# A change to a kernel

A Trainium2 kernel in Tile. Each change is traced through the code before it is run; then its result is given, and at the end why.

## The kernel

This version passes the check below.

~~~python
from contextlib import ExitStack
import concourse.bass as bass
import concourse.tile as tile
from concourse import mybir
from concourse._compat import with_exitstack
from concourse.masks import make_identity
F32 = mybir.dt.float32
I32 = mybir.dt.int32
AF = mybir.ActivationFunctionType
ALU = mybir.AluOpType
AX = mybir.AxisListType
P = 128
D = 256
NC_ = D // P
NH = 16
DH = D // NH
HB = P // DH
HID = 512
NM = HID // P
NE = 8
NG = 2
EPG = NE // NG
BB = 2
EPS = 1e-5
MASKED = -1.0e30
ALL_MASKED = -1.0e29
@with_exitstack
def kernel_body(
    ctx: ExitStack,
    tc: tile.TileContext,
    x: bass.AP,
    kv: bass.AP,
    kvT: bass.AP,
    mask: bass.AP,
    g_xattn: bass.AP,
    g_ffn: bass.AP,
    wT: bass.AP,
    b_o: bass.AP,
    w_inT: bass.AP,
    w1T: bass.AP,
    w_outT: bass.AP,
    w2T: bass.AP,
    wrT: bass.AP,
    b_r: bass.AP,
    out: bass.AP,
):
    nc = tc.nc
    NBLK, SK = kv.shape[0], kv.shape[1]
    TB = x.shape[0] // NBLK
    NT = TB // P
    QT = NT // BB
    VW = DH + 1
    NR = NG + NE
    cpool = ctx.enter_context(tc.tile_pool(name="const", bufs=1))
    p1 = ctx.enter_context(tc.tile_pool(name="p1", bufs=1))
    p2 = ctx.enter_context(tc.tile_pool(name="p2", bufs=2))
    p3 = ctx.enter_context(tc.tile_pool(name="p3", bufs=3))
    p4 = ctx.enter_context(tc.tile_pool(name="p4", bufs=4))
    ps_sc = ctx.enter_context(tc.tile_pool(name="ps_sc", bufs=1, space=bass.MemoryType.PSUM))
    ps_t = ctx.enter_context(tc.tile_pool(name="ps_t", bufs=2, space=bass.MemoryType.PSUM))
    ps_mm = ctx.enter_context(tc.tile_pool(name="ps_mm", bufs=4, space=bass.MemoryType.PSUM))
    x_v = x.rearrange("(n t p) d -> n p t d", p=P, t=NT)
    out_v = out.rearrange("(n p) d -> n p d", p=P)
    def load(i):
        s = {"i": i}
        s["x"] = p2.tile([P, NT, D], F32, tag="x", name=f"x_{i}")
        nc.sync.dma_start(s["x"], x_v[i])
        s["kT"] = p2.tile([P, BB, NC_, SK], F32, tag="kT", name=f"kT_{i}")
        nc.sync.dma_start(s["kT"], kvT[i])
        s["v"] = p2.tile([SK, BB, D], F32, tag="v", name=f"v_{i}")
        nc.sync.dma_start(s["v"], kv[i])
        s["mi"] = p2.tile([P, BB, SK], I32, tag="mi", name=f"mi_{i}")
        nc.sync.dma_start(s["mi"], mask[i].partition_broadcast(P))
        return s
    first = load(0)
    tgx = cpool.tile([P, 1], F32, tag="tgx", name="tgx")
    tgf = cpool.tile([P, 1], F32, tag="tgf", name="tgf")
    bo = cpool.tile([P, D], F32, tag="bo", name="bo")
    rb = cpool.tile([P, NR], F32, tag="rb", name="rb")
    wo_sb = cpool.tile([P, NC_, D], F32, tag="wo_sb", name="wo_sb")
    wr_sb = cpool.tile([P, NC_, NR], F32, tag="wr_sb", name="wr_sb")
    win_sb = cpool.tile([P, NC_, 2 * HID], F32, tag="win_sb", name="win_sb")
    w1_sb = cpool.tile([P, NC_, 2 * HID], F32, tag="w1_sb", name="w1_sb")
    wout_sb = cpool.tile([P, NM, D], F32, tag="wout_sb", name="wout_sb")
    w2_sb = cpool.tile([P, NM, NE * D], F32, tag="w2_sb", name="w2_sb")
    nc.scalar.dma_start(tgx, g_xattn.partition_broadcast(P))
    nc.scalar.dma_start(tgf, g_ffn.partition_broadcast(P))
    nc.scalar.dma_start(bo, b_o.partition_broadcast(P))
    nc.scalar.dma_start(rb, b_r.partition_broadcast(P))
    nc.scalar.dma_start(wo_sb, wT.rearrange("(c p) o -> p c o", p=P))
    nc.scalar.dma_start(wr_sb, wrT.rearrange("(c p) o -> p c o", p=P))
    nc.scalar.dma_start(win_sb, w_inT.rearrange("(c p) f -> p c f", p=P))
    nc.scalar.dma_start(w1_sb, w1T.rearrange("(c p) f -> p c f", p=P))
    nc.scalar.dma_start(wout_sb, w_outT.rearrange("(m p) o -> p m o", p=P))
    for m in range(NM):
        nc.scalar.dma_start(w2_sb[:, m, :], w2T[m * P : (m + 1) * P, :])
    ident = cpool.tile([P, P], F32, tag="ident", name="ident")
    make_identity(nc, ident)
    nhalf = cpool.tile([P, NT], F32, tag="nhalf", name="nhalf")
    nc.gpsimd.memset(nhalf, -0.5)
    hmask = cpool.tile([P, HB], F32, tag="hmask", name="hmask")
    nc.gpsimd.memset(hmask, 1.0)
    nc.gpsimd.affine_select(
        out=hmask, in_=hmask, compare_op=ALU.is_ge, fill=0.0,
        base=0, pattern=[[-DH, HB]], channel_multiplier=1,
    )
    nc.gpsimd.affine_select(
        out=hmask, in_=hmask, compare_op=ALU.is_ge, fill=0.0,
        base=DH - 1, pattern=[[DH, HB]], channel_multiplier=-1,
    )
    cmask = cpool.tile([P, QT, SK], F32, tag="cmask", name="cmask")
    nc.gpsimd.memset(cmask, 0.0)
    nc.gpsimd.affine_select(
        out=cmask, in_=cmask, compare_op=ALU.is_ge, fill=MASKED,
        base=0, pattern=[[P, QT], [-1, SK]], channel_multiplier=1,
    )
    low = cpool.tile([P, EPG, EPG], F32, tag="low", name="low")
    nc.gpsimd.memset(low, 1.0)
    nc.gpsimd.affine_select(
        out=low, in_=low, compare_op=ALU.is_gt, fill=0.0,
        base=0, pattern=[[1, EPG], [-1, EPG]], channel_multiplier=0,
    )
    nc.scalar.activation(tgx, tgx, AF.Tanh)
    nc.scalar.activation(tgf, tgf, AF.Tanh)
    nc.vector.tensor_scalar_mul(bo, bo, tgx)
    def stats(st, src, t):
        bn = p3.tile([P, 6], F32, tag="bn", name="bn")
        nc.vector.bn_stats(bn, src)
        nc.vector.bn_aggr(st[:, t, :], bn)
    def rstd_of(st, name):
        ve = p2.tile([P, NT], F32, tag="ve", name=f"ve_{name}")
        nc.vector.tensor_scalar_add(ve, st[:, :, 1], EPS)
        rs = p2.tile([P, NT], F32, tag="rs", name=f"rs_{name}")
        nc.gpsimd.tensor_tensor(rs, ve, nhalf, ALU.pow)
        return rs
    def norm_transpose(src, st, rs, dst, t):
        xn = p2.tile([P, D], F32, tag="xn", name="xn")
        nc.vector.tensor_scalar(
            xn, src, st[:, t, 0:1], rs[:, t : t + 1], ALU.subtract, ALU.mult
        )
        pt = ps_t.tile([P, 512], F32, tag="ps_t", name="pt")
        for c in range(NC_):
            nc.tensor.transpose(pt[:, c * P : (c + 1) * P], xn[:, c * P : (c + 1) * P], ident)
        nc.scalar.copy(
            dst[:, :, t * P : (t + 1) * P], pt[:, :D].rearrange("p (c q) -> p c q", c=NC_)
        )
    def pre(s):
        i = s["i"]
        s["kbd"] = []
        s["va"] = []
        for b in range(BB):
            kbd = p3.tile([P, NC_, HB, SK], F32, tag="kbd", name=f"kbd_{i}_{b}")
            for c in range(NC_):
                nc.gpsimd.tensor_tensor(
                    kbd[:, c],
                    s["kT"][:, b, c, :].unsqueeze(1).to_broadcast([P, HB, SK]),
                    hmask.unsqueeze(2).to_broadcast([P, HB, SK]),
                    ALU.mult,
                )
            s["kbd"].append(kbd)
            va = p4.tile([SK, NH, VW], F32, tag="va", name=f"va_{i}_{b}")
            nc.gpsimd.memset(va[:, :, DH:VW], 1.0)
            nc.gpsimd.tensor_copy(
                va[:, :, 0:DH], s["v"][:, b, :].rearrange("k (h d) -> k h d", d=DH)
            )
            s["va"].append(va)
        pad = p1.tile([P, BB, SK], F32, tag="pad", name=f"pad_{i}")
        nc.vector.tensor_scalar(pad, s["mi"], 1.0, MASKED, ALU.is_equal, ALU.mult)
        s["mb"] = p2.tile([P, BB, QT, SK], F32, tag="mb", name=f"mb_{i}")
        for b in range(BB):
            nc.vector.tensor_tensor(
                s["mb"][:, b], cmask, pad[:, b].unsqueeze(1).to_broadcast([P, QT, SK]), ALU.add
            )
        st = p2.tile([P, NT, 2], F32, tag="st", name=f"st_{i}")
        for t in range(NT):
            stats(st, s["x"][:, t, :], t)
        rs = rstd_of(st, f"a{i}")
        s["x1"] = p2.tile([P, NT, D], F32, tag="x1", name=f"x1_{i}")
        s["st2"] = p2.tile([P, NT, 2], F32, tag="st2", name=f"st2_{i}")
        s["qT"] = p1.tile([P, NC_, TB], F32, tag="qT", name=f"qT_{i}")
        for t in range(NT):
            yield
            norm_transpose(s["x"][:, t, :], st, rs, s["qT"], t)
        nc.gpsimd.tensor_tensor(
            s["x"], s["x"], bo.unsqueeze(1).to_broadcast([P, NT, D]), ALU.add
        )
        yield
    def scores(s, t, c):
        i, b, qt = s["i"], t // QT, t % QT
        HG = HB // 2
        sc = ps_sc.tile([P, 2, 512], F32, tag="sc", name=f"sc_{i}_{t}_{c}")
        for g in range(2):
            nc.tensor.matmul(
                sc[:, g, : HG * SK],
                lhsT=s["qT"][:, c, t * P : (t + 1) * P],
                rhs=s["kbd"][b][:, c, g * HG : (g + 1) * HG, :].rearrange("p h k -> p (h k)"),
                start=True,
                stop=True,
            )
        pr = p4.tile([P, HB, SK], F32, tag="pr", name=f"pr_{i}_{t}_{c}")
        nc.vector.tensor_tensor(
            pr.rearrange("p (g h) k -> p g h k", g=2),
            sc[:, :, : HG * SK].rearrange("p g (h k) -> p g h k", k=SK),
            s["mb"][:, b, qt, :].unsqueeze(1).unsqueeze(1).to_broadcast([P, 2, HG, SK]),
            ALU.add,
        )
        if c == 0:
            s["mx", t] = p3.tile([P, NC_, HB], F32, tag="mx", name=f"mx_{i}_{t}")
        mx = s["mx", t][:, c, :]
        nc.vector.tensor_reduce(mx, pr, AX.X, ALU.max)
        nc.vector.tensor_tensor(
            pr, pr, mx.unsqueeze(2).to_broadcast([P, HB, SK]), ALU.subtract
        )
        nc.scalar.activation(pr, pr, AF.Exp, scale=DH**-0.5)
        s["pr", t, c] = pr
    def transposed(s, t, c):
        i = s["i"]
        pr = s.pop(("pr", t, c))
        aT = p3.tile([SK, HB, P], F32, tag="aT", name=f"aT_{i}_{t}_{c}")
        HG = HB // 2
        for g in range(2):
            pt = ps_t.tile([P, 512], F32, tag="ps_t", name=f"ptr_{i}_{t}_{c}_{g}")
            for j in range(HG):
                nc.tensor.transpose(pt[:SK, j * P : (j + 1) * P], pr[:, g * HG + j, :], ident)
            dst = aT[:, g * HG : (g + 1) * HG, :].rearrange("k h q -> k (h q)")
            if g == 0:
                nc.scalar.copy(dst, pt[:SK, :])
            else:
                nc.vector.tensor_copy(dst, pt[:SK, :])
        s["aT", t, c] = aT
    def weighted(s, t):
        i, b = s["i"], t // QT
        av = ps_t.tile([P, 512], F32, tag="ps_t", name=f"av_{i}_{t}")
        for h in range(NH):
            nc.tensor.matmul(
                av[:, h * VW : (h + 1) * VW],
                lhsT=s["aT", t, h // HB][:, h % HB, :],
                rhs=s["va"][b][:, h, :],
                start=True,
                stop=True,
            )
        avv = av[:, : NH * VW].rearrange("p (h v) -> p h v", v=VW)
        mx = s["mx", t].rearrange("p c h -> p (c h)")
        rc = p3.tile([P, NH], F32, tag="rc", name=f"rc_{i}_{t}")
        nc.vector.scalar_tensor_tensor(rc, mx, ALL_MASKED, avv[:, :, DH], ALU.is_gt, ALU.mult)
        nc.vector.reciprocal(rc, rc)
        nc.vector.scalar_tensor_tensor(rc, mx, ALL_MASKED, rc, ALU.is_gt, ALU.mult)
        o = p2.tile([P, NH, DH], F32, tag="o", name=f"o_{i}_{t}")
        nc.vector.tensor_tensor(
            o, avv[:, :, 0:DH], rc.unsqueeze(2).to_broadcast([P, NH, DH]), ALU.mult
        )
        s["o", t] = o
    def o_transposed(s, t):
        i = s["i"]
        of = s.pop(("o", t)).rearrange("p h d -> p (h d)")
        pt = ps_t.tile([P, 512], F32, tag="ps_t", name=f"pot_{i}_{t}")
        for c in range(NC_):
            nc.tensor.transpose(pt[:, c * P : (c + 1) * P], of[:, c * P : (c + 1) * P], ident)
        oT = p2.tile([P, D], F32, tag="oT", name=f"oT_{i}_{t}")
        nc.scalar.copy(oT, pt[:, :D])
        s["oT", t] = oT
    def o_proj(s, t):
        i = s["i"]
        oT = s.pop(("oT", t))
        po = ps_t.tile([P, 512], F32, tag="ps_t", name=f"po_{i}_{t}")
        for c in range(NC_):
            nc.tensor.matmul(
                po[:, :D],
                lhsT=oT[:, c * P : (c + 1) * P],
                rhs=wo_sb[:, c, :],
                start=(c == 0),
                stop=(c == NC_ - 1),
            )
        x1 = s["x1"][:, t, :]
        nc.vector.scalar_tensor_tensor(
            x1, po[:, :D], tgx, s["x"][:, t, :], ALU.mult, ALU.add
        )
        stats(s["st2"], x1, t)
    def attend(s):
        for t in range(NT + 1):
            if t < NT:
                scores(s, t, 0)
                yield
            if t > 0:
                weighted(s, t - 1)
                yield
            if t < NT:
                scores(s, t, 1)
                yield
            if t > 0:
                o_transposed(s, t - 1)
                yield
            if t < NT:
                transposed(s, t, 0)
                yield
            if t > 0:
                o_proj(s, t - 1)
                yield
            if t < NT:
                transposed(s, t, 1)
                yield
    def route(s):
        i = s["i"]
        rs = rstd_of(s["st2"], f"f{i}")
        s["xT"] = p1.tile([P, NC_, TB], F32, tag="xT", name=f"xT_{i}")
        for t in range(NT):
            norm_transpose(s["x1"][:, t, :], s["st2"], rs, s["xT"], t)
            yield
        pl = ps_t.tile([P, 512], F32, tag="ps_t", name=f"pl_{i}")
        for t in range(NT):
            for c in range(NC_):
                nc.tensor.matmul(
                    pl[:, t * NR : (t + 1) * NR],
                    lhsT=s["xT"][:, c, t * P : (t + 1) * P],
                    rhs=wr_sb[:, c, :],
                    start=(c == 0),
                    stop=(c == NC_ - 1),
                )
        def small(tag, *shape):
            return p2.tile([P, NT, *shape], F32, tag=tag, name=f"{tag}_{i}")
        V = nc.vector
        lg = small("lg", NR)
        V.tensor_tensor(
            lg,
            pl[:, : NT * NR].rearrange("p (t r) -> p t r", r=NR),
            rb.unsqueeze(1).to_broadcast([P, NT, NR]),
            ALU.add,
        )
        gm = small("gm", 1)
        V.tensor_tensor(gm, lg[:, :, 0:1], lg[:, :, 1:2], ALU.max)
        ge = small("ge", NG)
        V.tensor_tensor(ge, lg[:, :, 0:NG], gm.to_broadcast([P, NT, NG]), ALU.subtract)
        nc.scalar.activation(ge, ge, AF.Exp)
        gs = small("gs", 1)
        V.tensor_tensor(gs, ge[:, :, 0:1], ge[:, :, 1:2], ALU.add)
        sel = small("sel", NG)
        V.tensor_tensor(sel[:, :, 0:1], lg[:, :, 0:1], lg[:, :, 1:2], ALU.is_ge)
        V.tensor_tensor(sel[:, :, 1:2], lg[:, :, 1:2], lg[:, :, 0:1], ALU.is_gt)
        el = small("el", EPG)
        eh = small("eh", EPG)
        V.tensor_tensor(
            el, lg[:, :, NG : NG + EPG], sel[:, :, 0:1].to_broadcast([P, NT, EPG]), ALU.mult
        )
        V.tensor_tensor(
            eh, lg[:, :, NG + EPG : NR], sel[:, :, 1:2].to_broadcast([P, NT, EPG]), ALU.mult
        )
        V.tensor_tensor(el, el, eh, ALU.add)
        em = small("em", 1)
        V.tensor_reduce(em, el, AX.X, ALU.max)
        ex = small("ex", EPG)
        V.tensor_tensor(ex, el, em.to_broadcast([P, NT, EPG]), ALU.subtract)
        nc.scalar.activation(ex, ex, AF.Exp)
        es = small("es", 1)
        V.tensor_reduce(es, ex, AX.X, ALU.add)
        q4 = [P, NT, EPG, EPG]
        ek = el.unsqueeze(2).to_broadcast(q4)
        ej = el.unsqueeze(3).to_broadcast(q4)
        gt = small("gt", EPG, EPG)
        eq = small("eq", EPG, EPG)
        V.tensor_tensor(gt, ek, ej, ALU.is_gt)
        V.tensor_tensor(eq, ek, ej, ALU.is_equal)
        V.tensor_tensor(eq, eq, low.unsqueeze(1).to_broadcast(q4), ALU.mult)
        V.tensor_tensor(gt, gt, eq, ALU.add)
        ahead = small("ahead", EPG)
        V.tensor_reduce(ahead, gt, AX.X, ALU.add)
        V.scalar_tensor_tensor(ex, ahead, 1.5, ex, ALU.is_lt, ALU.mult)
        V.tensor_tensor(es, es, gs, ALU.mult)
        V.reciprocal(es, es)
        V.tensor_scalar_mul(es, es, tgf)
        V.tensor_tensor(ex, ex, es.to_broadcast([P, NT, EPG]), ALU.mult)
        s["w"] = small("w", NG, EPG)
        for g in range(NG):
            V.tensor_tensor(
                s["w"][:, :, g, :],
                ex,
                sel[:, :, g : g + 1].to_broadcast([P, NT, EPG]),
                ALU.mult,
            )
        yield
    def attention(s):
        yield from attend(s)
        yield from route(s)
    def hidden(s):
        i = s["i"]
        s["g"] = p1.tile([P, NM, TB], F32, tag="gT", name=f"gT_{i}")
        s["h"] = p1.tile([P, NM, TB], F32, tag="hT", name=f"hT_{i}")
        for w, dst in ((win_sb, s["g"]), (w1_sb, s["h"])):
            for m in range(NM):
                ab = []
                for half in range(2):
                    ph = ps_mm.tile([P, 512], F32, tag="ps_mm", name=f"ph_{i}_{m}_{half}")
                    f0 = half * HID + m * P
                    for c in range(NC_):
                        nc.tensor.matmul(
                            ph[:, :TB],
                            lhsT=w[:, c, f0 : f0 + P],
                            rhs=s["xT"][:, c, :],
                            start=(c == 0),
                            stop=(c == NC_ - 1),
                        )
                    ab.append(ph)
                sa = p2.tile([P, TB], F32, tag="sa", name=f"sa_{i}_{m}")
                nc.scalar.activation(sa, ab[0][:, :TB], AF.Silu)
                nc.vector.tensor_tensor(dst[:, m, :], sa, ab[1][:, :TB], ALU.mult)
                yield
    def experts(s):
        i = s["i"]
        for t in range(NT):
            acc = p2.tile([P, D], F32, tag="acc", name=f"acc_{i}_{t}")
            py = ps_mm.tile([P, 512], F32, tag="ps_mm", name=f"pys_{i}_{t}")
            for m in range(NM):
                nc.tensor.matmul(
                    py[:, :D],
                    lhsT=s["g"][:, m, t * P : (t + 1) * P],
                    rhs=wout_sb[:, m, :],
                    start=(m == 0),
                    stop=(m == NM - 1),
                )
            nc.vector.scalar_tensor_tensor(
                acc, py[:, :D], tgf, s["x1"][:, t, :], ALU.mult, ALU.add
            )
            yield
            for e in range(0, NE, 2):
                py = ps_mm.tile([P, 512], F32, tag="ps_mm", name=f"py_{i}_{t}_{e}")
                for m in range(NM):
                    nc.tensor.matmul(
                        py,
                        lhsT=s["h"][:, m, t * P : (t + 1) * P],
                        rhs=w2_sb[:, m, e * D : (e + 2) * D],
                        start=(m == 0),
                        stop=(m == NM - 1),
                    )
                for k in range(2):
                    g, j = divmod(e + k, EPG)
                    nc.vector.scalar_tensor_tensor(
                        acc,
                        py[:, k * D : (k + 1) * D],
                        s["w"][:, t, g, j : j + 1],
                        acc,
                        ALU.mult,
                        ALU.add,
                    )
                if e + 2 == NE:
                    nc.sync.dma_start(out_v[i * NT + t], acc)
                yield
    def run(main, n_main, side, n_side):
        done = 0
        for k, _ in enumerate(main):
            while side is not None and done * n_main < (k + 1) * n_side:
                if next(side, "end") == "end":
                    side = None
                done += 1
        for _ in side or ():
            pass
    n_pre, n_att, n_exp, n_hid = NT + 1, 7 * NT + NT + 1, NT * (1 + NE // 2), 2 * NM
    cur = first
    for _ in pre(cur):
        pass
    for _ in attention(cur):
        pass
    for i in range(NBLK):
        nxt = load(i + 1) if i + 1 < NBLK else None
        run(hidden(cur), n_hid, pre(nxt) if nxt else None, n_pre + 1)
        run(experts(cur), n_exp, attention(nxt) if nxt else None, n_att + 4)
        cur = nxt
def kernel(
    x, ctx_1024, mask_BxS2_if0, g_xattn, g_ffn, L0_xattn_W, L0_xattn_b, L0_ffn_w_in,
    L0_ffn_w_out, L0_ffn_w1, L0_ffn_w2, L0_ffn_wg, L0_ffn_we, L0_ffn_gb, L0_ffn_eb,
):
    import numpy as np
    import concourse.bacc as bacc
    from concourse.bass_utils import run_bass_kernel_spmd
    x, ctx = np.asarray(x), np.asarray(ctx_1024)
    w2 = np.asarray(L0_ffn_w2)
    B, SQ, _ = x.shape
    SK = ctx.shape[1]
    NBLK = B // BB
    grouped = ctx.reshape(NBLK, BB, SK, D)
    ins = {
        "x": x.reshape(B * SQ, D),
        "kv": grouped.transpose(0, 2, 1, 3),
        "kvT": grouped.reshape(NBLK, BB, SK, NC_, P).transpose(0, 4, 1, 3, 2),
        "mask": np.asarray(mask_BxS2_if0).reshape(NBLK, BB, SK),
        "g_xattn": np.asarray(g_xattn),
        "g_ffn": np.asarray(g_ffn),
        "wT": np.asarray(L0_xattn_W).T,
        "b_o": np.asarray(L0_xattn_b),
        "w_inT": np.asarray(L0_ffn_w_in).T,
        "w1T": np.asarray(L0_ffn_w1).T,
        "w_outT": np.asarray(L0_ffn_w_out).T,
        "w2T": w2.transpose(2, 0, 1).reshape(w2.shape[2], -1),
        "wrT": np.concatenate([np.asarray(L0_ffn_wg), np.asarray(L0_ffn_we)]).T,
        "b_r": np.concatenate([np.asarray(L0_ffn_gb), np.asarray(L0_ffn_eb)]),
    }
    nc = bacc.Bacc("TRN2", target_bir_lowering=False, num_devices=1)
    arrays, args = {}, []
    for name, a in ins.items():
        a = np.ascontiguousarray(a)
        arrays[f"in_{name}"] = a
        args.append(
            nc.dram_tensor(f"in_{name}", a.shape, mybir.dt.from_np(a.dtype), kind="ExternalInput").ap()
        )
    res = nc.dram_tensor("out_0", (B * SQ, D), F32, kind="ExternalOutput").ap()
    with tile.TileContext(nc) as tc:
        kernel_body(tc, *args, res)
    r = run_bass_kernel_spmd(nc, [arrays], core_ids=[0])
    return r.results[0]["out_0"].reshape(B, SQ, D)
~~~

## The check

Each version is built for the chip and then run in the instruction-level simulator with its race detector on. The run must end, and the outputs must be finite and agree with the reference within bounds. A version can fail by a data race, a semaphore race, a deadlock, NaN or inf, wrong values, a read of memory that it has not written, or a refusal by the build. The simulator fills memory that was never written with NaN and refuses most reads of bytes that still belong to an earlier tile. Tile gives a tile its slot at its first write; tiles of one tag take their slots in the order in which the code first writes them, while other ready work may be reordered; a deadlock over slots is found when the kernel is built.

## Change 1, to the kernel above

~~~diff
--- before.py
+++ after.py
@@ -20,6 +20,10 @@
 NE = 8
 NG = 2
 EPG = NE // NG
+PAIRS = [(a, b) for a in range(EPG) for b in range(a + 1, EPG)]
+NP = len(PAIRS)
+NB = NG * NP
+REC = HID + D + 4
 BB = 2
 EPS = 1e-5
 MASKED = -1.0e30
@@ -42,6 +46,7 @@
     w2T: bass.AP,
     wrT: bass.AP,
     b_r: bass.AP,
+    bk: bass.AP,
     out: bass.AP,
 ):
     nc = tc.nc
@@ -51,6 +56,8 @@
     QT = NT // BB
     VW = DH + 1
     NR = NG + NE
+    NTOK = x.shape[0]
+    LAG = NB * (P - 1) // P
     cpool = ctx.enter_context(tc.tile_pool(name="const", bufs=1))
     p1 = ctx.enter_context(tc.tile_pool(name="p1", bufs=1))
     p2 = ctx.enter_context(tc.tile_pool(name="p2", bufs=2))
@@ -59,8 +66,8 @@
     ps_sc = ctx.enter_context(tc.tile_pool(name="ps_sc", bufs=1, space=bass.MemoryType.PSUM))
     ps_t = ctx.enter_context(tc.tile_pool(name="ps_t", bufs=2, space=bass.MemoryType.PSUM))
     ps_mm = ctx.enter_context(tc.tile_pool(name="ps_mm", bufs=4, space=bass.MemoryType.PSUM))
+    rows = tc.dram_tile([NB // 2 * NTOK, REC], F32, name="rows")
     x_v = x.rearrange("(n t p) d -> n p t d", p=P, t=NT)
-    out_v = out.rearrange("(n p) d -> n p d", p=P)
     def load(i):
         s = {"i": i}
         s["x"] = p2.tile([P, NT, D], F32, tag="x", name=f"x_{i}")
@@ -94,6 +101,34 @@
     nc.scalar.dma_start(wout_sb, w_outT.rearrange("(m p) o -> p m o", p=P))
     for m in range(NM):
         nc.scalar.dma_start(w2_sb[:, m, :], w2T[m * P : (m + 1) * P, :])
+    bks = cpool.tile([P, 6, NB], F32, tag="bks", name="bks")
+    nc.scalar.dma_start(bks, bk.partition_broadcast(P))
+    above = cpool.tile([P, P], F32, tag="above", name="above")
+    nc.gpsimd.memset(above, 1.0)
+    nc.gpsimd.affine_select(
+        out=above, in_=above, compare_op=ALU.is_gt, fill=0.0,
+        base=0, pattern=[[1, P]], channel_multiplier=-1,
+    )
+    ones = cpool.tile([P, P], F32, tag="ones", name="ones")
+    nc.gpsimd.memset(ones, 1.0)
+    tok = cpool.tile([P, NTOK // P], I32, tag="tok", name="tok")
+    nc.gpsimd.iota(tok, pattern=[[P, NTOK // P]], base=0, channel_multiplier=1)
+    prow = cpool.tile([P, 1], F32, tag="prow", name="prow")
+    nc.gpsimd.iota(
+        prow, pattern=[[1, 1]], base=0, channel_multiplier=1, allow_small_or_imprecise_dtypes=True
+    )
+    MAXS = LAG + NT + NB - 1
+    slot = cpool.tile([P, MAXS], F32, tag="slot", name="slot")
+    nc.gpsimd.iota(
+        slot, pattern=[[1, MAXS]], base=0, channel_multiplier=0, allow_small_or_imprecise_dtypes=True
+    )
+    unit = cpool.tile([P, NB], F32, tag="unit", name="unit")
+    nc.gpsimd.memset(unit, 1.0)
+    cnt0 = p2.tile([P, NB], F32, tag="cnt", name="cnt_init")
+    nc.gpsimd.memset(cnt0, 0.0)
+    done0 = p2.tile([P, NB], F32, tag="done", name="done_init")
+    nc.gpsimd.memset(done0, 0.0)
+    state = {"cnt": cnt0, "done": done0, "items": []}
     ident = cpool.tile([P, P], F32, tag="ident", name="ident")
     make_identity(nc, ident)
     nhalf = cpool.tile([P, NT], F32, tag="nhalf", name="nhalf")
@@ -326,6 +361,7 @@
             rb.unsqueeze(1).to_broadcast([P, NT, NR]),
             ALU.add,
         )
+        V.tensor_scalar_max(lg, lg, -3.0e38)
         gm = small("gm", 1)
         V.tensor_tensor(gm, lg[:, :, 0:1], lg[:, :, 1:2], ALU.max)
         ge = small("ge", NG)
@@ -363,50 +399,162 @@
         V.tensor_tensor(gt, gt, eq, ALU.add)
         ahead = small("ahead", EPG)
         V.tensor_reduce(ahead, gt, AX.X, ALU.add)
-        V.scalar_tensor_tensor(ex, ahead, 1.5, ex, ALU.is_lt, ALU.mult)
+        top = small("top", EPG)
+        V.tensor_single_scalar(top, ahead, 1.5, ALU.is_lt)
         V.tensor_tensor(es, es, gs, ALU.mult)
         V.reciprocal(es, es)
         V.tensor_scalar_mul(es, es, tgf)
         V.tensor_tensor(ex, ex, es.to_broadcast([P, NT, EPG]), ALU.mult)
-        s["w"] = small("w", NG, EPG)
+        pr6 = small("pr6", NP)
+        wt = small("wt", 2, NP)
+        k = 0
+        for a in range(EPG - 1):
+            n = EPG - 1 - a
+            sh = [P, NT, n]
+            V.tensor_tensor(
+                pr6[:, :, k : k + n],
+                top[:, :, a : a + 1].to_broadcast(sh), top[:, :, a + 1 : EPG], ALU.mult,
+            )
+            V.tensor_tensor(
+                wt[:, :, 0, k : k + n],
+                pr6[:, :, k : k + n], ex[:, :, a : a + 1].to_broadcast(sh), ALU.mult,
+            )
+            V.tensor_tensor(
+                wt[:, :, 1, k : k + n], pr6[:, :, k : k + n], ex[:, :, a + 1 : EPG], ALU.mult
+            )
+            k += n
+        s["wab"] = small("wab", 2)
+        V.tensor_reduce(s["wab"], wt, AX.X, ALU.add)
+        oh = small("oh", NB)
         for g in range(NG):
             V.tensor_tensor(
-                s["w"][:, :, g, :],
-                ex,
-                sel[:, :, g : g + 1].to_broadcast([P, NT, EPG]),
-                ALU.mult,
-            )
+                oh[:, :, g * NP : (g + 1) * NP],
+                pr6, sel[:, :, g : g + 1].to_broadcast([P, NT, NP]), ALU.mult,
+            )
+        pk = ps_t.tile([P, 512], F32, tag="ps_t", name=f"pk_{i}")
+        ohf = oh.rearrange("p t b -> p (t b)")
+        nc.tensor.matmul(pk[:, : NT * NB], lhsT=above, rhs=ohf, start=True, stop=True)
+        nc.tensor.matmul(pk[:, 128 : 128 + NT * NB], lhsT=ones, rhs=ohf, start=True, stop=True)
         yield
+        rank = pk[:, : NT * NB].rearrange("p (t b) -> p t b", b=NB)
+        tot = pk[:, 128 : 128 + NT * NB].rearrange("p (t b) -> p t b", b=NB)
+        pos = small("pos", NB)
+        for t in range(NT):
+            V.tensor_tensor(pos[:, t, :], rank[:, t, :], state["cnt"], ALU.add)
+            cnt = p2.tile([P, NB], F32, tag="cnt", name=f"cnt_{i}_{t}")
+            V.tensor_tensor(cnt, state["cnt"], tot[:, t, :], ALU.add)
+            state["cnt"] = cnt
+        s["cnt"] = state["cnt"]
+        V.tensor_tensor(pos, pos, bks[:, 3:4, :].to_broadcast([P, NT, NB]), ALU.mult)
+        V.tensor_tensor(pos, pos, bks[:, 0:1, :].to_broadcast([P, NT, NB]), ALU.add)
+        V.tensor_tensor(pos, pos, oh, ALU.mult)
+        posf = small("posf", 1)
+        V.tensor_reduce(posf, pos, AX.X, ALU.add)
+        s["pos"] = p2.tile([P, NT, 1], I32, tag="posi", name=f"posi_{i}")
+        V.tensor_copy(s["pos"], posf)
+        yield
+    def listing(name, n, total, last):
+        V = nc.vector
+        def small(tag, *shape, dt=F32):
+            pool = p2 if tag in ("item", "got") else p1
+            return pool.tile([P, *shape], dt, tag=f"{tag}{n}", name=f"{tag}_{name}")
+        ci = small("ci", NB, dt=I32)
+        if last:
+            V.tensor_scalar_add(ci, total, float(P - 1))
+        else:
+            V.tensor_copy(ci, total)
+        V.tensor_single_scalar(ci, ci, P.bit_length() - 1, ALU.arith_shift_right)
+        av = small("av", NB)
+        V.tensor_copy(av, ci)
+        V.tensor_tensor(av, av, state["done"], ALU.subtract)
+        cum = small("cum", NB)
+        V.tensor_tensor_scan(cum, unit, av, 0.0, ALU.mult, ALU.add)
+        before = small("before", NB)
+        V.tensor_tensor(before, cum, av, ALU.subtract)
+        sh = [P, n, NB]
+        sl = slot[:, :n].unsqueeze(2).to_broadcast(sh)
+        mine = small("mine", n, NB)
+        other = small("other", n, NB)
+        V.tensor_tensor(mine, cum.unsqueeze(1).to_broadcast(sh), sl, ALU.is_gt)
+        V.tensor_tensor(other, before.unsqueeze(1).to_broadcast(sh), sl, ALU.is_gt)
+        V.tensor_tensor(mine, mine, other, ALU.subtract)
+        skip = small("skip", NB)
+        V.tensor_tensor(skip, state["done"], before, ALU.subtract)
+        V.tensor_scalar_mul(skip, skip, float(P))
+        at = small("at", n, NB)
+        V.scalar_tensor_tensor(
+            at, sl, float(P), skip.unsqueeze(1).to_broadcast(sh), ALU.mult, ALU.add
+        )
+        got = small("got", n, 6)
+        def take(j, values):
+            V.tensor_tensor(other, mine, values, ALU.mult)
+            V.tensor_reduce(got[:, :, j : j + 1], other, AX.X, ALU.add)
+        if last:
+            V.tensor_tensor(other, total.unsqueeze(1).to_broadcast(sh), at, ALU.subtract)
+            take(3, other)
+            take(4, bks[:, 3:4, :].to_broadcast(sh))
+            take(5, bks[:, 5:6, :].to_broadcast(sh))
+        V.tensor_tensor(at, at, bks[:, 3:4, :].to_broadcast(sh), ALU.mult)
+        V.tensor_tensor(at, at, bks[:, 4:5, :].to_broadcast(sh), ALU.add)
+        take(0, at)
+        take(1, bks[:, 1:2, :].to_broadcast(sh))
+        take(2, bks[:, 2:3, :].to_broadcast(sh))
+        item = small("item", n, 3, dt=I32)
+        V.tensor_copy(item, got[:, :, 0:3])
+        if not last:
+            add = small("add", NB)
+            V.tensor_reduce(add, mine.rearrange("p s b -> p b s"), AX.X, ALU.add)
+            done = p2.tile([P, NB], F32, tag="done", name=f"done_{name}")
+            V.tensor_tensor(done, state["done"], add, ALU.add)
+            state["done"] = done
+        return [(f"{name}_{k}", item, k, got[:, k, 3:6] if last else None) for k in range(n)]
     def attention(s):
         yield from attend(s)
         yield from route(s)
-    def hidden(s):
+    def dense(s):
         i = s["i"]
         s["g"] = p1.tile([P, NM, TB], F32, tag="gT", name=f"gT_{i}")
-        s["h"] = p1.tile([P, NM, TB], F32, tag="hT", name=f"hT_{i}")
-        for w, dst in ((win_sb, s["g"]), (w1_sb, s["h"])):
-            for m in range(NM):
-                ab = []
-                for half in range(2):
-                    ph = ps_mm.tile([P, 512], F32, tag="ps_mm", name=f"ph_{i}_{m}_{half}")
-                    f0 = half * HID + m * P
-                    for c in range(NC_):
-                        nc.tensor.matmul(
-                            ph[:, :TB],
-                            lhsT=w[:, c, f0 : f0 + P],
-                            rhs=s["xT"][:, c, :],
-                            start=(c == 0),
-                            stop=(c == NC_ - 1),
-                        )
-                    ab.append(ph)
-                sa = p2.tile([P, TB], F32, tag="sa", name=f"sa_{i}_{m}")
-                nc.scalar.activation(sa, ab[0][:, :TB], AF.Silu)
-                nc.vector.tensor_tensor(dst[:, m, :], sa, ab[1][:, :TB], ALU.mult)
-                yield
-    def experts(s):
-        i = s["i"]
+        for m in range(NM):
+            ab = []
+            for half in range(2):
+                ph = ps_mm.tile([P, 512], F32, tag="ps_mm", name=f"ph_{i}_{m}_{half}")
+                f0 = half * HID + m * P
+                for c in range(NC_):
+                    nc.tensor.matmul(
+                        ph[:, :TB],
+                        lhsT=win_sb[:, c, f0 : f0 + P],
+                        rhs=s["xT"][:, c, :],
+                        start=(c == 0),
+                        stop=(c == NC_ - 1),
+                    )
+                ab.append(ph)
+            sa = p2.tile([P, TB], F32, tag="sa", name=f"sa_{i}_{m}")
+            nc.scalar.activation(sa, ab[0][:, :TB], AF.Silu)
+            nc.vector.tensor_tensor(s["g"][:, m, :], sa, ab[1][:, :TB], ALU.mult)
+            yield
         for t in range(NT):
-            acc = p2.tile([P, D], F32, tag="acc", name=f"acc_{i}_{t}")
+            ab = []
+            for half in range(2):
+                ph = ps_mm.tile([P, HID], F32, tag="ps_mm", name=f"pr_{i}_{t}_{half}")
+                for c in range(NC_):
+                    nc.tensor.matmul(
+                        ph,
+                        lhsT=s["xT"][:, c, t * P : (t + 1) * P],
+                        rhs=w1_sb[:, c, half * HID : (half + 1) * HID],
+                        start=(c == 0),
+                        stop=(c == NC_ - 1),
+                    )
+                ab.append(ph)
+            sa = p2.tile([P, HID], F32, tag="sa", name=f"sr_{i}_{t}")
+            nc.scalar.activation(sa, ab[0], AF.Silu)
+            rec = p3.tile([P, REC], F32, tag="rec", name=f"rec_{i}_{t}")
+            nc.gpsimd.tensor_copy(rec[:, HID + D : HID + D + 2], s["wab"][:, t, :])
+            nc.gpsimd.tensor_copy(
+                rec[:, HID + D + 2 : HID + D + 3].bitcast(I32), tok[:, i * NT + t : i * NT + t + 1]
+            )
+            nc.gpsimd.memset(rec[:, HID + D + 3 : REC], 0.0)
+            nc.vector.tensor_tensor(rec[:, 0:HID], sa, ab[1], ALU.mult)
+            yield
             py = ps_mm.tile([P, 512], F32, tag="ps_mm", name=f"pys_{i}_{t}")
             for m in range(NM):
                 nc.tensor.matmul(
@@ -417,32 +565,80 @@
                     stop=(m == NM - 1),
                 )
             nc.vector.scalar_tensor_tensor(
-                acc, py[:, :D], tgf, s["x1"][:, t, :], ALU.mult, ALU.add
+                rec[:, HID : HID + D], py[:, :D], tgf, s["x1"][:, t, :], ALU.mult, ALU.add
+            )
+            nc.gpsimd.indirect_dma_start(
+                out=rows,
+                out_offset=bass.IndirectOffsetOnAxis(ap=s["pos"][:, t, :], axis=0),
+                in_=rec,
+                in_offset=None,
             )
             yield
-            for e in range(0, NE, 2):
-                py = ps_mm.tile([P, 512], F32, tag="ps_mm", name=f"py_{i}_{t}_{e}")
-                for m in range(NM):
-                    nc.tensor.matmul(
-                        py,
-                        lhsT=s["h"][:, m, t * P : (t + 1) * P],
-                        rhs=w2_sb[:, m, e * D : (e + 2) * D],
-                        start=(m == 0),
-                        stop=(m == NM - 1),
-                    )
-                for k in range(2):
-                    g, j = divmod(e + k, EPG)
-                    nc.vector.scalar_tensor_tensor(
-                        acc,
-                        py[:, k * D : (k + 1) * D],
-                        s["w"][:, t, g, j : j + 1],
-                        acc,
-                        ALU.mult,
-                        ALU.add,
-                    )
-                if e + 2 == NE:
-                    nc.sync.dma_start(out_v[i * NT + t], acc)
+    def pair_tile(one):
+        name, item, k, left = one
+        first = nc.sync.value_load(
+            item[0:1, k, 0:1], min_val=0, max_val=NB // 2 * NTOK - P
+        )
+        r = p3.tile([P, REC], F32, tag="r", name=f"r_{name}")
+        nc.sync.dma_start(r, rows[bass.ds(first, P), :])
+        e_at = [
+            nc.tensor.value_load(item[0:1, k, 1 + j : 2 + j], min_val=0, max_val=(NE - 1) * D)
+            for j in range(2)
+        ]
+        ids = r[:, HID + D + 2 : HID + D + 3].bitcast(I32)
+        if left is not None:
+            idf = p3.tile([P, 2], F32, tag="idf", name=f"idf_{name}")
+            nc.vector.tensor_copy(idf[:, 0:1], ids)
+            nc.vector.scalar_tensor_tensor(
+                idf[:, 1:2], prow, left[:, 1:2], left[:, 2:3], ALU.mult, ALU.add
+            )
+            nc.vector.tensor_tensor(idf[:, 1:2], idf[:, 1:2], left[:, 0:1], ALU.is_lt)
+            nc.vector.tensor_scalar_add(idf[:, 0:1], idf[:, 0:1], -float(NTOK))
+            nc.vector.tensor_tensor(idf[:, 0:1], idf[:, 0:1], idf[:, 1:2], ALU.mult)
+            ids = p3.tile([P, 1], I32, tag="ids", name=f"ids_{name}")
+            nc.vector.tensor_scalar_add(ids, idf[:, 0:1], float(NTOK))
+        pt = ps_mm.tile([P, 512], F32, tag="ps_mm", name=f"hp_{name}")
+        for m in range(NM):
+            nc.tensor.transpose(pt[:, m * P : (m + 1) * P], r[:, m * P : (m + 1) * P], ident)
+        hT = p2.tile([P, NM, P], F32, tag="hT", name=f"hT_{name}")
+        nc.scalar.copy(hT.rearrange("p m q -> p (m q)"), pt)
+        yield
+        py = ps_mm.tile([P, 512], F32, tag="ps_mm", name=f"py_{name}")
+        for j in range(2):
+            for m in range(NM):
+                nc.tensor.matmul(
+                    py[:, j * D : (j + 1) * D],
+                    lhsT=hT[:, m, :],
+                    rhs=w2_sb[:, m, bass.ds(e_at[j], D)],
+                    start=(m == 0),
+                    stop=(m == NM - 1),
+                )
+            if j == 0:
                 yield
+        acc = p3.tile([P, D], F32, tag="acc", name=f"acc_{name}")
+        src = r[:, HID : HID + D]
+        for j in range(2):
+            nc.vector.scalar_tensor_tensor(
+                acc,
+                py[:, j * D : (j + 1) * D],
+                r[:, HID + D + j : HID + D + j + 1],
+                src,
+                ALU.mult,
+                ALU.add,
+            )
+            src = acc
+        nc.gpsimd.indirect_dma_start(
+            out=out,
+            out_offset=bass.IndirectOffsetOnAxis(ap=ids, axis=0),
+            in_=acc,
+            in_offset=None,
+            bounds_check=NTOK - 1,
+            oob_is_err=False,
+        )
+        yield
+    def chain(*parts):
+        for p in parts:
+            yield from p
     def run(main, n_main, side, n_side):
         done = 0
         for k, _ in enumerate(main):
@@ -452,17 +648,30 @@
                 done += 1
         for _ in side or ():
             pass
-    n_pre, n_att, n_exp, n_hid = NT + 1, 7 * NT + NT + 1, NT * (1 + NE // 2), 2 * NM
+    n_pre, n_att = NT + 1, 7 * NT + 1 + NT + 3
     cur = first
     for _ in pre(cur):
         pass
     for _ in attention(cur):
         pass
+    queue, n_done = [], 0
     for i in range(NBLK):
         nxt = load(i + 1) if i + 1 < NBLK else None
-        run(hidden(cur), n_hid, pre(nxt) if nxt else None, n_pre + 1)
-        run(experts(cur), n_exp, attention(nxt) if nxt else None, n_att + 4)
+        main = chain(dense(cur), *(pair_tile(k) for k in queue))
+        run(
+            main, 3 * NT + 3 * len(queue),
+            chain(pre(nxt), attention(nxt)) if nxt else None, n_pre + n_att,
+        )
+        queue, n = [], NT * (i + 1) - LAG - n_done
+        if nxt and n > 0:
+            queue = listing(f"q{i}", n, cur["cnt"], False)
+            n_done += n
+        if i + 2 == NBLK:
+            rest = listing("last", NBLK * NT + NB - 1 - n_done, nxt["cnt"], True)
         cur = nxt
+    for one in rest:
+        for _ in pair_tile(one):
+            pass
 def kernel(
     x, ctx_1024, mask_BxS2_if0, g_xattn, g_ffn, L0_xattn_W, L0_xattn_b, L0_ffn_w_in,
     L0_ffn_w_out, L0_ffn_w1, L0_ffn_w2, L0_ffn_wg, L0_ffn_we, L0_ffn_gb, L0_ffn_eb,
@@ -491,6 +700,17 @@
         "w2T": w2.transpose(2, 0, 1).reshape(w2.shape[2], -1),
         "wrT": np.concatenate([np.asarray(L0_ffn_wg), np.asarray(L0_ffn_we)]).T,
         "b_r": np.concatenate([np.asarray(L0_ffn_gb), np.asarray(L0_ffn_eb)]),
+        "bk": np.array(
+            [
+                [b // 2 * B * SQ + b % 2 * (B * SQ - 1) for b in range(NB)],
+                [(g * EPG + a) * D for g in range(NG) for a, _ in PAIRS],
+                [(g * EPG + b) * D for g in range(NG) for _, b in PAIRS],
+                [1 - b % 2 * 2 for b in range(NB)],
+                [b // 2 * B * SQ + b % 2 * (B * SQ - P) for b in range(NB)],
+                [b % 2 * (P - 1) for b in range(NB)],
+            ],
+            np.float32,
+        ),
     }
     nc = bacc.Bacc("TRN2", target_bir_lowering=False, num_devices=1)
     arrays, args = {}, []
~~~

### Trace

**Step 1. Hunks in order.**
- Constants: PAIRS has 6 entries, NP = 6, NB = 12, REC = 512+256+4 = 772.
- Body head: input `bk`; LAG = 12*127//128 = 11; DRAM tile `rows` [6*NTOK, 772]; `out_v` removed.
- Setup: `bks`, `above`, `ones`, `tok`, `prow`, `slot`, `unit`, and first `cnt` and `done` tiles (p2, two slots).
- `route`: clamp of `lg`, pair one-hot `oh`, weights `wab`, PSUM tile `pk` on tag ps_t, positions `posi`.
- `listing`: work items from counts, tags suffixed by n.
- `dense`: replaces `hidden` and half of `experts`; builds `rec` and scatters it to `rows`.
- `pair_tile`: reads 128 rows, transposes, runs two experts, scatters to `out`.
- Driver: new pacing, queue and `rest`; host array `bk` [6, 12].

**Step 2. Bucket choice.** `ahead` gives distinct ranks 0..3 because ties go through `low`, so `ahead < 1.5` leaves exactly two ones. `sel` is complementary (is_ge against is_gt) after the clamp. Products over a<b fill pr6 columns 0-2, 3-4 and 5, the order of PAIRS. Exactly one of 12 entries in `oh` is 1. The weights take `ex[a]` into column 0 and `ex[b]` into column 1, matching rows 1 and 2 of `bk`. This agrees.

**Step 3. Rank.** `above[k,q]` is 1 where q-k > 0, so `lhsT=above` gives the count of earlier partitions. `ones` gives the totals. With NT = 4 the first group covers columns 0..47 and the second 128..175 of one bank. Does the second start flag harm the first? It clears bits, not data, as the Trainium skill's PSUM page states, and the first group has no further matmul. Each addition on the Vector engine has one PSUM input. Values are small integers, exact in fp32.

**Step 4. Row addresses.** Even bucket: b//2*NTOK + rank. Odd bucket: b//2*NTOK + NTOK-1 - rank. The two grow towards each other and hold at most NTOK tokens together, so no duplicates arise. The highest tile start is 5*NTOK + NTOK-P = 6*NTOK-P, exactly the `max_val`. An odd tile k starts at base+NTOK-P-kP, which row 4 of `bk` gives.

**Step 5. Number of items.** After i+1 blocks the full tiles number at least NT(i+1) - 11, since 12 remainders of 127 make 11.9 tiles. The queue takes NT(i+1)-11-n_done, so only full tiles are taken. For NT = 4: i = 0 and 1 give none, i = 2 gives 1, later trips with a `nxt` give 4. The last list has NBLK*NT+11-n_done, at most NT+22, equal to MAXS = 11+NT+11. Sum of ceilings is at most NBLK*NT+11. The bound holds. `rest` is set when i+2 == NBLK, so NBLK of at least 2 is needed; the input shape is not printed.

**Step 6. Listing arithmetic.** `cum > s` minus `before > s` is one-hot over the bucket that owns slot s. `at` = (s + done - before)*128, the index inside the bucket. An unused slot has all zeros: first = 0, experts 0, `left` = (0,0,0). The scan computes unit*state + av, a prefix sum. Shapes [P,n,12] match in every `take`.

**Step 7. Slot of `cnt`.** `listing(f"q{i}", n, cur["cnt"], False)` is traced after `attention(nxt)`, which writes four newer `cnt` tiles on two slots. Can that lock? cnt_{i+1}_1 needs the slot of cnt_i_3, released only after the listing reads it. The listing needs cnt_i_3, the previous `done`, and its own tags; nothing it needs lies behind cnt_{i+1}_1. As ready work it may go ahead, so there is no cycle.

**Step 8. Slot of `xT`.** `route(nxt)` may write xT_{i+1} in the trace before the last `dense(cur)` matmul reads xT_i. `dense` uses ps_mm, sa and rec, none held by the side generator, so it can finish and release xT. `posi` and `wab` have two slots for two live blocks. `item` likewise: q_{i-1} is consumed in trip i while q_i is written after. No cycle appears.

**Step 9. `rows` ordering.** The scatter and `nc.sync.dma_start(r, rows[bass.ds(first, P), :])` touch one tracked tile, so the reads wait for the earlier scatters. Queue q_i is processed in trip i+1, after `dense(i)` was traced. Scatters to `out` name each token once. The id is carried as raw int32 bits; the GpSimd copy has int32 on both sides.

**Step 10. Partial tiles.** Does the last list read only written rows? Take a bucket with 200 tokens: tile 1 starts at index 128, and `left` is 72. Rows 72..127 of that tile lie past the bucket. Over 6*NTOK rows, only NTOK are ever scattered, and no fill of `rows` is printed. So `r` gets rows never written. An unused slot also reads rows 0..127, written only if bucket 0 or 1 reaches them. With up to twelve partial buckets this happens on practically any input.

**Step 11. What follows in those rows.** The check fills unwritten memory with NaN. The id path survives: `ids` is read as an integer, hence finite, multiplied by 0 and set to NTOK, and `bounds_check=NTOK - 1` drops it. The data path has no such mask: `nc.tensor.transpose(pt[...], r[...], ident)` takes NaN rows. The Trainium skill describes this as a matmul with the identity, `out = in.T @ identity`. If taken numerically, NaN*0 spreads a bad row into every column of `pt`, hence into valid tokens. If moved exactly, NaN stays in column q of `hT`, then in row q of `py` and `acc`, which are dropped at the scatter. Even then NaN appears on the way, in PSUM and in `acc`.

**Step 12. Remaining places.** `w2_sb[:, m, bass.ds(e_at[j], D)]` has an upper bound of 7*256 = 1792, inside 2048. PSUM banks are 2+2+4 = 8 as before. The py halves are sequential groups at disjoint columns, the first finished before the second starts. SBUF gains rec and r (3*3088 each) plus lists and loses the large hT; SK is not printed, so the total cannot be formed.

**Step 13. Weighing.** Routing, bounds, slots and order close. The certain fault candidate is the unfilled tail of `rows`, reaching the transpose as NaN. A pass remains possible if the transpose moves values exactly and NaN in discarded rows is tolerated, with `bounds_check` as the closing line. The forecast is NaN on the way or in the output, with unwritten-read refusal as the next likeliest name for the same fault.

Verdict before the run: it produces NaN or inf (chance of passing: 42 in 100).

### Result

The version produced NaN or inf.

~~~text
NonfiniteError: rows_81 has 28564 nan elements, 28.90625%
~~~

## Trying a fix

Step 10 found it. `rows_81` is the DRAM tile `rows`: one window of 128 rows by 772 has 98816 elements, and 28564 is 37 rows of 772, or 28.90625%. Those 37 rows were never scattered. Zeros must be written to all of `rows` before the first scatter.

~~~diff
--- before.py
+++ after.py
@@ -129,4 +129,8 @@
     done0 = p2.tile([P, NB], F32, tag="done", name="done_init")
     nc.gpsimd.memset(done0, 0.0)
+    blank = p3.tile([P, REC], F32, tag="rec", name="rec_blank")
+    nc.gpsimd.memset(blank, 0.0)
+    for k in range(NB // 2 * NTOK // P):
+        nc.sync.dma_start(rows[k * P : (k + 1) * P, :], blank)
     state = {"cnt": cnt0, "done": done0, "items": []}
     ident = cpool.tile([P, P], F32, tag="ident", name="ident")
~~~

The loop covers all 6*NTOK rows, so partial tiles and unused slots read finite values, and `left` still sends their ids to NTOK. The scatters write the same tile and wait for the fills. `blank` borrows a `rec` slot, so no space is added. The risk is a hidden second fault in the dynamic expert slices or the bounded scatter, neither of which a completed run has confirmed. Chance of passing: 80 in 100.

The patched version passed the check.

The passing run confirms that rows with defined contents cure the fault, and it shows no second one; it was not run on a chip. Every row that is read now holds either a zero fill or a scattered token, and the packing stays whole. "Zeros must be written to all of `rows`" is too wide: only rows read without a scattered token need them. The price is 6·NTOK/P extra writes on `nc.sync`; the first scatter waits for these writes.

## Why change 1 failed

The deciding rule is the check's: memory that was never written holds NaN, and a `dma_start` that reads such rows as float from a DRAM tile as its source is reported at the read, whatever becomes of the values later. Before the change no DRAM scratch existed. The hidden values stayed in `s["h"]`, which was written whole before `experts` read it, and `acc` went to `out` by fixed addresses, so no read depended on how the tokens fell into buckets.

On a chip those rows would hold arbitrary bits. Their own results are dropped by `bounds_check=NTOK - 1`. The Trainium skill's TensorE page gives the transpose as a matmul against the identity; whether an fp32 NaN there stays in its own column was not tested, so the harm to valid tokens is unclear.

The trace in hindsight. Step 10 decided it: "only NTOK are ever scattered, and no fill of `rows` is printed".

The first result settles the doubt in step 13 whether NaN in rows that are later discarded is tolerated: it is not, so the transpose question of step 11 did not have to be answered and stays open. It also shows the fault reported as NaN, not as the unwritten-read refusal that step 13 ranked next.

Steps 3, 5 and 7 used NT = 4 and step 12 left SK open, shapes that are not printed; the bound NT + 22 in step 5 holds for any NT. The slot orders of steps 7 and 8 built. The pass of the patched version bears out, for these inputs, the addresses, the list, the dynamic expert slices and the bounded scatter.

To carry over. When a change packs rows into a DRAM scratch by data-dependent index and reads them back in whole 128-row tiles, check who writes the padding rows and the target of unused slots. Masking only the final scatter does not cover the read.
